# Bidirectional selective-scan block followed by a top-2 mixture of experts

A Trainium2 kernel in raw Bass, and a series of changes to it. Each change is traced through the code, then its result is given.

Two batches in two directions are processed as 256 units, each one state index `n` for a pair of 128-channel blocks over half the sequence. The vector engine runs the scans, GpSimd multiplies most of the scanned states into `hc`, and PE adds `hc` into the two `Y` banks by identity matmuls, `LAG` = 2 units behind. Projections, convolutions, gates and output blocks are slotted between units by `side_work` on PSUM banks 6 and 7. Banks are handed round by turns: `take` waits for `freed[p]` to reach the earlier turns, the producer raises `full[p]`, and the reader raises `freed[p]`. After the units the last four tiles get their logits, tokens are routed to their top two of eight experts, fetched by indirect DMA, and their results are added into `out`; every cross-engine order is an explicit semaphore.

## The inputs

The reference program's inputs, by name, type and shape:

~~~text
x: float32 [2, 1024, 256]
cond_8: float32 [2, 8]
L0_cond_W_base: float32 [256, 256]
L0_cond_b_base: float32 [256]
L0_cond_As: float32 [8, 16, 256]
L0_cond_Bs: float32 [8, 256, 16]
L0_attn_in_proj_w: float32 [1024, 256]
L0_attn_out_proj_w: float32 [256, 512]
L0_attn_conv_w_f: float32 [512, 4]
L0_attn_conv_b_f: float32 [512]
L0_attn_x_proj_w_f: float32 [48, 512]
L0_attn_dt_proj_w_f: float32 [512, 16]
L0_attn_dt_proj_b_f: float32 [512]
L0_attn_A_log_f: float32 [512, 16]
L0_attn_D_f: float32 [512]
L0_attn_conv_w_r: float32 [512, 4]
L0_attn_conv_b_r: float32 [512]
L0_attn_x_proj_w_r: float32 [48, 512]
L0_attn_dt_proj_w_r: float32 [512, 16]
L0_attn_dt_proj_b_r: float32 [512]
L0_attn_A_log_r: float32 [512, 16]
L0_attn_D_r: float32 [512]
L0_cond2_weight: float32 [8, 256, 256]
L0_cond2_mask: float32 [256, 256]
L0_cond2_bias: float32 [256]
L0_ffn_Wg: float32 [256, 8]
L0_ffn_bg: float32 [8]
L0_ffn_W1: float32 [8, 256, 1024]
L0_ffn_W2: float32 [8, 1024, 256]
L0_ffn_W3: float32 [8, 256, 1024]
~~~

## The kernel

This version passes the check below. Parts that the changes do not touch are left out, as marked.

~~~python
from contextlib import ExitStack
import numpy as np
import concourse.bass as bass
from concourse import mybir
F = mybir.dt.float32
I32 = mybir.dt.int32
U32 = mybir.dt.uint32
ALU = mybir.AluOpType
ACT = mybir.ActivationFunctionType
AX = mybir.AxisListType
NB, T, C = 2, 1024, 256
DI, NS, RK, KC = 512, 16, 16, 4
XD = RK + 2 * NS
E, H = 8, 1024
NTT = NB * T // 128
NT = (2 * NB * T + E * 127) // 128
PAD = KC - 1
NQ, NA = 2 * NB, 2 * NTT
TPB = T // 128
SL, TH = 64, T // 2
NU = NQ * SL
OWN_EVERY, OWN_AT = 4, 3
NR, ND, NH, NP, KD, LAG, EV, NW = 3, 3, 3, 3, 6, 2, 4, 3
def at(q, s):
    return q * SL + s
STEP_AT = {3: (0, 0, 1), 22: (0, 1, 0), 36: (0, 1, 1), 54: (1, 0, 0), at(1, 3): (1, 0, 1),
# ... lines 27 to 29 left out
CONV_SLOTS = {1: (24, 26, 30, 32, 38, 40, 44, 46),
              2: (at(1, 10), at(1, 12), at(1, 16), at(1, 18), at(1, 24), at(1, 26), at(1, 30), at(1, 32)),
              3: (at(1, 59), at(1, 61), at(2, 21), at(2, 23), at(2, 27), at(2, 29), at(2, 36), at(2, 38))}
CONV_AT = {9 + 2 * m_: (0, m_, 1) for m_ in range(4)}
CONV_AT |= {i: (q_, g // 2, g % 2) for q_, slots in CONV_SLOTS.items() for g, i in enumerate(slots)}
XD_AT = {19: (0, 1), 50: (1, 0), 52: (1, 1), at(1, 38): (2, 0), at(1, 40): (2, 1), at(2, 42): (3, 0), at(2, 44): (3, 1)}
AHEAD = 8
KEEP_AT = {i + AHEAD + 1: q_ for i, (q_, h_) in XD_AT.items() if h_}
X1_AT = {0: (0, 1, 0), 1: (0, 1, 1), 56: (1, 0, 0), 57: (1, 0, 1), 59: (1, 1, 0), 60: (1, 1, 1)}
IN_AT = {5 + m_: (0, m_, 1) for m_ in range(4)}
IN_AT |= {i: (1, k // 2, k % 2) for k, i in enumerate((62, 63, at(1, 1), at(1, 2), at(1, 5), at(1, 6), at(1, 8), at(1, 9)))}
GATE_AT = {at(1, 44): (0, 1, 0), at(1, 45): (0, 1, 1), at(1, 49): (0, 1, 2), at(1, 50): (0, 1, 3),
           at(2, 3): (0, 0, 0), at(2, 4): (0, 0, 1), at(2, 8): (0, 0, 2), at(2, 9): (0, 0, 3),
           at(3, 30): (1, 1, 0), at(3, 31): (1, 1, 1), at(3, 35): (1, 1, 2), at(3, 36): (1, 1, 3)}
GATES = list(GATE_AT.values())
LATE_AT = {at(2, 57): 0, at(2, 61): 1, at(3, 6): 2, at(3, 10): 3}
YG_AT = {g + 3: x for g, x in GATE_AT.items() if g + 3 < NU}
XT_AT = {at(1, 56): (0, 1), at(2, 15): (0, 0), at(3, 42): (1, 1), at(3, 55): (1, 0)}
XT_NO = {(0, 1): 2, (0, 0): 3, (1, 1): 4, (1, 0): 5}
OUT_AT = {at(1, 55): (0, 1, 0), at(1, 56): (0, 1, 1), at(2, 14): (0, 0, 0), at(2, 15): (0, 0, 1),
          at(3, 41): (1, 1, 0), at(3, 42): (1, 1, 1)}
TILE_AT = {at(2, 49): (0, 4), at(2, 53): (0, 5), at(2, 62): (0, 6), at(3, 2): (0, 7),
           at(3, 11): (0, 0), at(3, 15): (0, 1), at(3, 19): (0, 2), at(3, 23): (0, 3),
           at(3, 46): (1, 4), at(3, 50): (1, 5), at(3, 54): (1, 6), at(3, 58): (1, 7)}
TILES = list(TILE_AT.values()) + [(1, i) for i in range(4)]
TILE_NO = {x: k for k, x in enumerate(TILES)}
ROUTE = ["ed", "idx", "oh0", "oh1", "mm", "dn", "rc", "wt", "tot"] + [f"cs{e}" for e in range(E)] + [
# ... lines 57 to 59 left out
RT = {name: k + 1 for k, name in enumerate(ROUTE)}
def build(nc, d, out):
    ctx = ExitStack()
    with ctx:
        def sb(name, shape, dt=F):
            return ctx.enter_context(nc.sbuf_tensor(name, shape, dt))
        def sem(name):
            return ctx.enter_context(nc.semaphore("s_" + name))
        class Arena:
            def __init__(self, tensor):
                self.tensor, self.at = tensor, 0
# ... lines 71 to 78 left out
        Y = [ctx.enter_context(nc.psum_tensor(f"ps_y{j}", [128, TH], F)) for j in range(2)]
        DU = ctx.enter_context(nc.psum_tensor("ps_du", [128, TH], F))
        U = ctx.enter_context(nc.psum_tensor("ps_u", [128, TH], F))
        DE = [ctx.enter_context(nc.psum_tensor(f"ps_de{k}", [128, TH], F)) for k in range(2)]
        P2 = [ctx.enter_context(nc.psum_tensor(f"ps{i}", [128, 512], F)) for i in range(2)]
        PS = Y + [DU, U] + DE + P2
        X_dram = nc.dram_tensor("X_scratch", (NB * T, C), F, kind="Internal").ap()
        bc_dram = nc.dram_tensor("bc_scratch", (NB * 2, 2 * NS, T), F, kind="Internal").ap()
        arena = sb("arena", [128, 42 * T + 8 * PAD])
        am = Arena(arena)
        X = [am.view(2, T) for _ in range(NB)]
# ... lines 90 to 130 left out
        HB = [slice(0, 512), slice(512, 1024)]
# ... lines 132 to 157 left out
        l_w2 = [sem(f"l_w2_{k}") for k in range(NW)]
        l_xi = [sem(f"l_xi{k}") for k in range(3)]
        l_add = sem("l_add")
        W0, W1, WX, WL = 4 * 16, 9 * 16, 2 * 16, 4 * 16
        full = [sem(f"full{p}") for p in range(8)]
        freed = [sem(f"freed{p}") for p in range(8)]
        dv_bss, pe_wm, dv_wm, dv_An, ac_A, gp_dz, gp_pad, gp_dw = (
            sem(n) for n in ("bss", "pwm", "wm", "An", "A", "dz", "pad", "gdw"))
        ac_cv0, dv_cv, ac_xc, ac_cd, ac_sp, ac_se, ac_ln, gp_dt = (
            sem(n) for n in ("cv0", "cv", "xc", "cd", "sp", "se", "ln", "dt"))
        ac_dA, dv_du, gp_du, dv_u, gp_u, dv_sA, dv_sB, ac_hl, gp_hc, pe_y = (
            sem(n) for n in ("dA", "du", "gdu", "u", "gu_", "sA", "sB", "hl", "hc", "y"))
        dv_hc, dv_hl = sem("dhc"), sem("dhl")
        ac_dgD, pe_D, ac_ev = (sem(n) for n in ("dgD", "D", "ev"))
        ac_z = sem("z")
        ac_X, ac_XT, pe_lg, dv_mx, dv_lg = (sem(n) for n in ("X", "XT", "lg", "mx", "lgt"))
        dv_rt, ac_ex, pe_rx, gp_rw, pe_inv = (sem(n) for n in ("rt", "ex", "rx", "rw", "inv"))
        dv_xw, pe_tx, ac_xT, pe_gu, ac_sg, dv_hm, pe_yy, ac_yo = (
            sem(n) for n in ("xw", "tx", "xT", "gu", "sg", "hm", "yy", "yo"))
        def whole(t):
            return t[tuple(slice(None) for _ in t.shape)]
        def unit(i):
            q, s = divmod(i, SL)
            return q, s // 32, s // 16 % 2, s % 16
        def width_at(q, th, m):
            return (8 * q + 4 * th + m) % KD
        def own(i):
            return i % OWN_EVERY == OWN_AT
        def owned(i):
            return (i - OWN_AT) // OWN_EVERY + 1
        def cols_of(q, th):
            return slice(th * TH, th * TH + TH) if q % 2 == 0 else slice(T - th * TH - TH, T - th * TH)
        def nth_sum(q, th, m):
            return 8 * q + 4 * th + m + 1
        def has_x(e, q, m, h):
            if q == 0 and h == 0:
                e.wait_ge(ac_xc, m + 1)
            else:
                is_read(e, ("cv", q, m, 1 - h if q % 2 else h))
        def tile_buffers(b, i):
            return i % 2, stg[:, i % 2, 0, :], stg[:, i % 2, 1, :], stg[:, i % 2, 2, :]
        place, turns, taken, early_turns = {}, [0] * 8, [0] * 8, []
        def is_full(e, name):
            p, k = place[name]
            e.wait_ge(full[p], k)
            return p
        def is_read(e, name):
            p, k = place[name]
            e.wait_ge(freed[p], k)
        blk = ctx.enter_context(nc.Block())
        @blk.tensor
        def _(e):
            def take(name, banks):
                p = min(banks, key=lambda c: taken[c])
                taken[p] = len(place) + 1
                if turns[p]:
                    e.wait_ge(freed[p], turns[p])
                turns[p] += 1
                place[name] = (p, turns[p])
                return p
            def is_free(name):
                p, k = place[name]
                e.wait_ge(freed[p], k)
            early, both_side = [0, 1, 2, 3, 6, 7], [6, 7]
            def x1(b, h, m, banks):
# ... lines 223 to 225 left out
                for k in range(2):
                    t = e.matmul(PS[p][:, :], wmT[:, b, k, m * 128:m * 128 + 128], X[b][:, k, HB[h]],
                                 start=(k == 0), stop=(k == 1))
                t.then_inc(full[p], 1)
            def in_proj(b, m, h, banks):
                for mm_ in range(2):
                    is_free(("x1", b, mm_, h))
                p = take(("in", b, m, h), banks)
                for k in range(2):
                    t = e.matmul(PS[p][:, :], ipT[:, k, m * 128:m * 128 + 128], X[b][:, k, HB[h]],
                                 start=(k == 0), stop=(k == 1))
                t.then_inc(full[p], 1)
            def x_rows(q, h, banks, ks=(0, 1, 2, 3)):
                if ks[0] == 0:
# ... lines 240 to 245 left out
                if ks[-1] == 3:
                    t.then_inc(full[p], 1)
            def conv(q, m, h, ks, banks):
                if ks[0] == 0:
# ... lines 250 to 260 left out
            def step_width(q, th, m, banks):
                is_free(("xd", q, th))
                p = take(("dt", q, th, m), banks)
                e.matmul(PS[p][:, :], dtT[:, q % 2, m * 128:m * 128 + 128], xd[0:RK, HB[th]], start=True,
                         stop=True).then_inc(full[p], 1)
# ... lines 266 to 276 left out
            def gate(b, h, m, banks):
                p = take(("z", b, h, m), banks)
                for k in range(2):
                    t = e.matmul(PS[p][:, :], ipT[:, k, DI + m * 128:DI + m * 128 + 128], X[b][:, k, HB[h]],
                                 start=(k == 0), stop=(k == 1))
                t.then_inc(full[p], 1)
            def out_block(b, h, mo, banks, ks=(0, 1, 2, 3)):
                if ks[0] == 0:
                    take(("o", b, h, mo), banks)
                p = place["o", b, h, mo][0]
                for k in ks:
                    if (b, h) == (1, 0):
                        e.wait_ge(dv_lg, k + 1)
                    else:
                        is_free(("z", b, h, k))
                    t = e.matmul(PS[p][:, :], opT[:, k, mo * 128:mo * 128 + 128], ya[:, k, HB[h]],
                                 start=(k == 0), stop=(k == 3))
                if ks[-1] == 3:
                    t.then_inc(full[p], 1)
# ... lines 296 to 308 left out
            def tile_T(b, i, banks):
                sX = tile_buffers(b, i)[1]
                e.wait_ge(ac_X, TILE_NO[b, i] + 1)
                p = take(("XT", b, i), banks)
                for k in range(2):
                    t = e.transpose(PS[p][:, k * 128:k * 128 + 128], sX[:, k * 128:k * 128 + 128], ident[:, :])
                t.then_inc(full[p], 1)
            def tile_lg(b, i):
                sT, p = tile_buffers(b, i)[3], place["XT", b, i][0]
                e.wait_ge(ac_XT, TILE_NO[b, i] + 1)
                for k in range(2):
                    e.matmul(PS[p][:, 0:E], sT[:, k * 128:k * 128 + 128], wg[:, k, :], start=(k == 0), stop=False)
                e.matmul(PS[p][:, 0:E], ones_r, bgr, start=False, stop=True).then_inc(pe_lg, 1)
            def add(i):
                q, th, pr, n = unit(i)
                for j in range(2):
                    m = 2 * pr + j
                    if n == 0:
                        if i >= 16:
                            qe, the, pre, _ = unit(i - 16)
                            if qe == 3 and the:
                                e.wait_ge(dv_lg, 2 * pre + j + 1)
                            else:
                                e.wait_ge(ac_ev, nth_sum(qe, the, 2 * pre + j))
                        e.wait_ge(ac_dgD, i // 16 * 2 + j + 1)
                        has_x(e, q, m, th)
                        e.matmul(Y[j][:, :], diag[:, 2 + j, :], xc[q % 2][:, m, HB[th]], start=True,
                                 stop=False).then_inc(pe_D, 1)
                    if n == 5 + j and q % 2:
                        e.wait_ge(ac_ev, nth_sum(q - 1, 1 - th, m))
                        e.matmul(Y[j][:, :], ident[:, :], ya[:, m, cols_of(q, th)], start=False, stop=False)
                e.wait_ge(gp_hc, i + 1)
                if own(i):
                    e.wait_ge(dv_hc, owned(i))
                for j in range(2):
                    t = e.matmul(Y[j][:, :], ident[:, :], hc[:, i % NP, j, :], start=False, stop=(n == 15))
                t.then_inc(pe_y, 1)
# ... lines 346 to 373 left out
            for p in range(2):
                e.wait_ge(freed[p], turns[p])
            def side_work(i):
                side = both_side
                for w in range(2):
                    if i - w in STEP_AT:
                        q, th, pr = STEP_AT[i - w]
                        step_width(q, th, 2 * pr + w, side)
                if i in CONV_AT:
                    conv(*CONV_AT[i], (0, 1), side)
                if i - 1 in CONV_AT:
                    conv(*CONV_AT[i - 1], (2, 3), side)
                if i in XD_AT:
                    x_rows(*XD_AT[i], side, (0, 1))
                if i - 1 in XD_AT:
                    x_rows(*XD_AT[i - 1], side, (2, 3))
                if i in X1_AT:
                    x1(*X1_AT[i], side)
                if i in IN_AT:
                    in_proj(*IN_AT[i], side)
                if i in GATE_AT:
                    gate(*GATE_AT[i], side)
                if i in LATE_AT:
                    gate(1, 0, LATE_AT[i], side)
                if i in OUT_AT:
                    out_block(*OUT_AT[i], side, (0, 1))
                if i - 1 in OUT_AT:
                    out_block(*OUT_AT[i - 1], side, (2, 3))
                if i in TILE_AT:
                    tile(*TILE_AT[i], side)
                if i - 2 in TILE_AT:
                    tile_T(*TILE_AT[i - 2], side)
                if i - 4 in TILE_AT:
                    tile_lg(*TILE_AT[i - 4])
                if i >= NU - 2:
                    out_block(1, 0, i - NU + 2, side, (0, 1))
            def last_x2(i):
                cols = slice(i * 128, i * 128 + 128)
                p = take(("x2", 1, i), [2, 3, 6, 7])
                for w in range(2):
                    at_w = slice(w * C, w * C + C)
                    for k in range(2):
                        e.matmul(PS[p][:, at_w], X[1][:, k, cols], wbot[:, 1, k, :], start=(k == 0), stop=False)
                    e.matmul(PS[p][:, at_w], ones_r, bias2, start=False, stop=(w == 0))
                for k in range(2):
                    t = e.matmul(PS[p][:, C + k * 128:C + k * 128 + 128], X[1][:, k, cols], ident[:, :], start=False,
                                 stop=(k == 1))
                t.then_inc(full[p], 1)
            for i in range(NU + LAG):
                if i < NU:
                    side_work(i)
                if i >= LAG:
                    add(i - LAG)
            for k in (2, 3):
                for mo in range(2):
                    out_block(1, 0, mo, both_side, (k,))
            e.wait_ge(dv_sA, NU)
            e.wait_ge(dv_sB, NU)
            e.wait_ge(dv_hc, owned(NU - 1))
            for c in range(2):
                take(("xT2", c), [2 + c])
            for k in range(2):
                is_free(("o", 1, 0, k))
                for c in range(2):
                    t = e.matmul(PS[2 + c][:, :], wbot[:, 1, k, c * 128:c * 128 + 128], X[1][:, k, HB[0]],
                                 start=(k == 0), stop=(k == 1))
                    if k == 1:
                        t.then_inc(full[2 + c], 1)
            for i in range(4):
                p = take(("lg", i), [(4, 5, 0, 1)[i]])
                for c in range(2):
                    is_free(("xT2", c))
                    e.matmul(PS[p][:, 0:E], sTt[c][:, i * 128:i * 128 + 128], wg[:, c, :], start=(c == 0), stop=False)
                e.matmul(PS[p][:, 0:E], ones_r, bgr, start=False, stop=True).then_inc(full[p], 1)
            last_x2(0)
            def warm(n):
                for _ in range(n):
                    e.matmul(PS[5][:, :], ident[:, :], opT[:, 0:2, :].rearrange("p k o -> p (k o)"), start=True,
                             stop=True)
            mf = mm.rearrange("p a e -> p (a e)")
            e.wait_ge(dv_rt, RT["mm"])
            e.wait_ge(l_rc, 16)
            e.matmul(PS[1][:, 0:128], ones, mf, start=True, stop=True).then_inc(pe_rx, 1)
            e.matmul(PS[0][:, 0:128], triu, mf, start=True, stop=True).then_inc(pe_rx, 1)
            for i in range(1, 4):
                last_x2(i)
            for p in range(8):
                e.wait_ge(freed[p], turns[p])
            e.wait_ge(gp_rw, 1)
            for c in range(NA):
                if c % 8 == 0:
                    e.wait_ge(dv_rt, RT[f"hot{c // 8}"])
                t = e.matmul(PS[4][:, 0:2 * NT], hot[:, c, :], rhs[:, c, :, :].rearrange("p w i -> p (w i)"),
                             start=(c == 0), stop=(c == NA - 1))
            t.then_inc(pe_inv, 1)
            warm(4)
            def tx(i):
                e.wait_ge(dv_xw, i + 1)
                if i:
                    e.wait_ge(ac_xT, i)
                else:
                    e.wait_ge(dv_rt, RT["inv"])
                for k in range(2):
                    t = e.transpose(PS[4][:, k * 128:k * 128 + 128], xw[:, i % 2, k * 128:k * 128 + 128], ident[:, :])
                t.then_inc(pe_tx, 1)
# ... lines 479 to 511 left out
        def _(e):
            def x1(b, h):
                for m in range(2):
                    p = is_full(e, ("x1", b, m, h))
                    if m == 0:
                        is_full(e, ("x1", b, 1, h))
                    e.activation(X[b][:, m, HB[h]], PS[p][:, :], ACT.Identity, bias=bb[:, m:m + 1]).then_inc(freed[p], 1)
            def in_proj(b, m, h):
                p = is_full(e, ("in", b, m, h))
                if b:
                    for half in range(2):
                        is_full(e, ("cv", 1, m, half))
                e.activation(xp[:, m, PAD + h * 512:PAD + h * 512 + 512], PS[p][:, :], ACT.Copy).then_inc(freed[p], 1)
            def first_conv(m):
                is_read(e, ("in", 0, m, 0))
                e.activation(xc[0][:, m, HB[0]], xp[:, m, 0:TH], ACT.Identity, bias=cb[:, 0, m:m + 1],
                             scale=cw[:, 0, m, 0:1]).then_inc(ac_cv0, 1)
            def first_silu(m):
                e.wait_ge(dv_cv, 3 * (m + 1))
                e.activation(xc[0][:, m, HB[0]], xc[0][:, m, HB[0]], ACT.Silu).then_inc(ac_xc, 1)
            def conv_diag(q, m):
                if m >= 2 or q >= 1:
                    is_full(e, ("cv", q, m - 2, 1) if m >= 2 else ("cv", q - 1, m + 2, 1))
                for k in range(KC):
                    t = e.activation(cdiag[:, m % 2, k, :], ident[:, :], ACT.Copy, scale=cw[:, q % 2, m, k:k + 1])
                t.then_inc(ac_cd, 1)
# ... lines 538 to 546 left out
            def x_rows(q, h):
                p = is_full(e, ("xd", q, h))
                if q:
                    e.wait_ge(l_bc, 16 * q + 16)
                    for m in range(4):
                        is_full(e, ("dt", q - 1, 1, m))
                e.activation(xd[:, HB[h]], PS[p][0:XD, :], ACT.Copy).then_inc(freed[p], 1)
            def step_width(q, th, m):
                k = 8 * q + 4 * th + m
                if k >= KD:
                    e.wait_ge(ac_dA, 16 * ((k - KD) // 2) + 16)
                    e.wait_ge(gp_du if m % 2 else dv_du, (k - KD) // 2 + 1)
                p = is_full(e, ("dt", q, th, m))
                bias = dtb[:, q % 2, m:m + 1]
                e.activation(dt[:, width_at(q, th, m), :], PS[p][:, :], ACT.Relu, bias=bias).then_inc(ac_sp, 1)
                if k >= 2:
                    e.wait_ge(gp_dt, k - 1)
                e.activation(sc1[:, m % 2, :], PS[p][:, :], ACT.Abs, bias=bias).then_inc(freed[p], 1)
            def step_exp(q, th, pr):
                for j in range(2):
                    is_read(e, ("dt", q, th, 2 * pr + j))
                    e.activation(sc1[:, j, :], sc1[:, j, :], ACT.Exp, scale=-1.0).then_inc(ac_se, 1)
            def step_ln(q, th, pr):
                for j in range(2):
                    k = 8 * q + 4 * th + 2 * pr + j
                    e.wait_ge(ac_se, k + 1)
                    e.activation(sc1[:, j, :], sc1[:, j, :], ACT.Ln, bias=1.0).then_inc(ac_ln, 1)
            def gate(b, h, m):
                p = is_full(e, ("z", b, h, m))
                if (b, h) == (1, 0):
                    e.activation(zl[m], PS[p][:, :], ACT.Silu).then_inc(freed[p], 1)
                else:
                    e.activation(PS[p][:, :], PS[p][:, :], ACT.Silu).then_inc(ac_z, 1)
# ... lines 580 to 600 left out
            def keep_last(i):
                q, th, pr, n = unit(i)
                e.wait_ge(dv_sB, i + 1)
                j = 1 if own(i) else 0
                e.activation(hlast[:, 2 * pr + j:2 * pr + 2, n], hh[:, i % NH, j:2, TH - 1], ACT.Copy).then_inc(ac_hl, 1)
# ... lines 606 to 615 left out
            def tile(b, i):
                st, sX, sB, sT = tile_buffers(b, i)
                p = is_full(e, ("x2", b, i))
                if st < 2 and TILE_NO[b, i] >= 2:
                    e.wait_ge(l_st[st], 32 * (TILE_NO[b, i] // 2))
                e.activation(sX, PS[p][:, 0:C], ACT.Copy).then_inc(ac_X, 1)
            def tile_T(b, i):
                st, sX, sB, sT = tile_buffers(b, i)
                p = is_full(e, ("XT", b, i))
                if st < 2 and TILE_NO[b, i] >= 2:
                    e.wait_ge(pe_lg, TILE_NO[b, i] - 1)
                e.activation(sT, PS[p][:, 0:C], ACT.Copy).then_inc(ac_XT, 1)
            e.wait_ge(l_x0, WX)
            x1(0, 0)
            e.wait_ge(l_w, W1)
            e.activation(An[:, :, :, :], Al[:, :, :, :], ACT.Exp).then_inc(ac_A, 1)
            e.wait_ge(gp_pad, 1)
            e.wait_ge(l_dump, 16)
            for m in range(4):
                in_proj(0, m, 0)
                first_conv(m)
            for m in range(4):
                first_silu(m)
            x_rows(0, 0)
            for m in range(2):
                step_width(0, 0, m)
            step_exp(0, 0, 0)
            step_ln(0, 0, 0)
            for m in range(2):
                conv_diag(0, m)
            e.wait_ge(dv_An, 1)
            for i in range(NU):
                decay(i)
                if i >= 2 and unit(i - 2)[1] == 0:
                    keep_last(i - 2)
                if i >= EV and (i - EV) % 16 == 15 and i - EV < at(3, 32):
                    evac(i - EV)
                for w in range(2):
                    if i - 2 - w in STEP_AT:
                        q, th, pr = STEP_AT[i - 2 - w]
                        step_width(q, th, 2 * pr + w)
                if i - 4 in STEP_AT:
                    step_exp(*STEP_AT[i - 4])
# ... lines 659 to 686 left out
            e.wait_ge(l_late, WL)
            e.activation(sTt[0], PS[p][:, :], ACT.Identity, bias=b2c[:, 0:1]).then_inc(freed[p], 1)
            e.wait_ge(dv_rt, RT["ed"])
            e.activation(ed, ed, ACT.Exp).then_inc(ac_ex, 1)
            for i in range(4):
                p = is_full(e, ("x2", 1, i))
                e.activation(xc[0][:, i, 0:2 * C], PS[p][:, :], ACT.Copy).then_inc(freed[p], 1)
            def xT(i):
                e.wait_ge(pe_tx, i + 1)
                if i >= 2:
                    e.wait_ge(pe_gu, 4 * (i - 2) + 4)
                e.activation(xsT[:, i % 2, :, :].rearrange("p k t -> p (k t)"), PS[4][:, 0:C], ACT.Copy).then_inc(ac_xT, 1)
            def silu_gu(i, c):
                e.wait_ge(pe_gu, 4 * i + 2 * c + 1)
                if i:
                    e.wait_ge(dv_hm, 2 * (i - 1) + c + 1)
                e.activation(sg[:, c, :], PS[c][:, :], ACT.Silu).then_inc(ac_sg, 1)
            def y_out(i):
                e.wait_ge(pe_yy, i + 1)
                if i >= 3:
                    e.wait_ge(l_add, 16 * (i - 2))
                e.activation(yo[:, i % 3, :], PS[7][:, 0:C], ACT.Copy).then_inc(ac_yo, 1)
# ... lines 709 to 718 left out
        def _(e):
            def first_conv(m, k):
                if k == 1:
                    e.wait_ge(ac_cv0, m + 1)
                else:
                    e.wait_ge(dv_cv, 3 * m + k - 1)
                acc = xc[0][:, m, HB[0]]
                e.scalar_tensor_tensor(acc, xp[:, m, k:k + TH], cw[:, 0, m, k:k + 1], acc, ALU.mult,
                                       ALU.add).then_inc(dv_cv, 1)
            def second_weights(b):
                p = is_full(e, ("wb", b))
                e.tensor_tensor(wbot[:, b, :, :].rearrange("p k o -> p (k o)"), X[1][:, 0, 0:512], PS[p][:, :],
                                ALU.mult).then_inc(freed[p], 1)
            def du(i):
                q, th, pr, n = unit(i)
# ... lines 734 to 737 left out
                e.tensor_tensor(DU[:, :], dt[:, width_at(q, th, 2 * pr), :], xc[q % 2][:, 2 * pr, HB[th]],
                                ALU.mult).then_inc(dv_du, 1)
            def u(i):
                turn = i // 2
# ... lines 742 to 746 left out
                e.wait_ge(l_ring[turn % NR], 32 * (turn // NR + 1))
                e.tensor_tensor(U[:, :], DU[:, :], ring[:, turn % NR, 0, i % 2, :], ALU.mult).then_inc(dv_u, 1)
            def scans(i):
                q, th, pr, n = unit(i)
# ... lines 751 to 755 left out
                if th:
                    e.wait_ge(ac_hl, 32 * q + (x + 1 if x >= NH else 32 + x - NH + 1))
                elif x >= NH:
                    e.wait_ge(ac_hl, 32 * q + x - NH + 1)
                e.tensor_tensor_scan(hh[:, i % NH, 1, :], DE[i % 2][:, :], uA[:, i // 2 % 2, i % 2, :],
                                     hlast[:, 2 * pr + 1, n:n + 1] if th else 0.0, ALU.mult, ALU.add).then_inc(dv_sA, 1)
                e.wait_ge(dv_u, i + 1)
                e.tensor_tensor_scan(U[:, :] if own(i) else hh[:, i % NH, 0, :], dA[:, i % ND, :], U[:, :],
                                     hlast[:, 2 * pr, n:n + 1] if th else 0.0, ALU.mult, ALU.add).then_inc(dv_sB, 1)
            def own_product(i):
                q, th, pr, n = unit(i)
# ... lines 767 to 770 left out
                if i >= NP:
                    e.wait_ge(pe_y, i - NP + 1)
                e.tensor_tensor(hc[:, i % NP, 0, :], U[:, :], ring[:, turn % NR, 1, i % 2, :], ALU.mult).then_inc(dv_hc, 1)
            def gated(b, h, m):
                p = place["z", b, h, m][0]
                e.wait_ge(ac_z, GATES.index((b, h, m)) + 1)
                e.wait_ge(ac_ev, nth_sum(2 * b + 1, 1 - h, m))
                e.tensor_tensor(ya[:, m, HB[h]], ya[:, m, HB[h]], PS[p][:, :], ALU.mult).then_inc(freed[p], 1)
            def last_gated(m):
                e.wait_ge(pe_y, at(3, 32 + 16 * (m // 2) + 16))
                is_read(e, ("z", 1, 0, m))
                e.tensor_tensor(ya[:, m, HB[0]], Y[m % 2][:, ::-1], zl[m], ALU.mult).then_inc(dv_lg, 1)
            def out_block(b, h, mo):
                p = is_full(e, ("o", b, h, mo))
                e.wait_ge(l_x, 16 * XT_NO[b, h])
                e.tensor_tensor(X[b][:, mo, HB[h]], PS[p][:, :], X[b][:, mo, HB[h]], ALU.add).then_inc(freed[p], 1)
            def tile(b, i):
                st, sX, sB, sT = tile_buffers(b, i)
                p = place["x2", b, i][0]
                e.wait_ge(ac_X, TILE_NO[b, i] + 1)
                if st < 2 and TILE_NO[b, i] >= 2:
                    e.wait_ge(l_st[st], 32 * (TILE_NO[b, i] // 2))
                e.tensor_tensor(sB, PS[p][:, C:2 * C], sX, ALU.add).then_inc(freed[p], 1)
            def tile_top(b, i):
                tt = b * TPB + i
                p = place["XT", b, i][0]
                e.wait_ge(pe_lg, TILE_NO[b, i] + 1)
                e.max(mx[:, tt, :], PS[p][:, 0:E]).then_inc(dv_mx, 1)
                e.wait_ge(dv_mx, TILE_NO[b, i] + 1)
                e.max_index(mi[:, tt, :], mx[:, tt, :], PS[p][:, 0:E]).then_inc(freed[p], 1)
            def small_work(i):
                if i in YG_AT:
                    gated(*YG_AT[i])
                if i - 2 in OUT_AT:
                    out_block(*OUT_AT[i - 2])
                if i - 2 in TILE_AT:
                    tile(*TILE_AT[i - 2])
                if i - 4 in TILE_AT:
                    tile_top(*TILE_AT[i - 4])
                if i == at(3, 50):
                    for m in range(2):
                        last_gated(m)
            e.wait_ge(l_w0, W0)
            for b in range(NB):
                e.tensor_scalar(bss[:, b, :], bst[:, :], wrep[:, b:b + 1], 2.0, ALU.mult, ALU.mult).then_inc(dv_bss, 1)
            for b in range(NB):
                e.wait_ge(pe_wm, b + 1)
                e.tensor_tensor(wmT[:, b, :, :], PS[b][:, :].rearrange("p (k o) -> p k o", k=2), wbT[:, :, :],
                                ALU.add).then_inc(dv_wm, 1)
            e.wait_ge(ac_A, 1)
            e.tensor_scalar(An[:, :, :, :], An[:, :, :, :], -1.0, None, ALU.mult).then_inc(dv_An, 1)
            for m in range(4):
                for k in range(1, KC):
                    first_conv(m, k)
            for b in range(NB):
                second_weights(b)
            for p in range(2, 4):
                if early_turns[p]:
                    e.wait_ge(freed[p], early_turns[p])
            for i in range(NU):
                if i % 16 == 0:
                    du(i)
                u(i)
                scans(i)
                if own(i):
                    own_product(i)
                small_work(i)
            for m in range(2, 4):
                last_gated(m)
            for mo in range(2):
                out_block(1, 0, mo)
            p = is_full(e, ("xT2", 1))
            e.wait_ge(l_late, WL)
            e.tensor_scalar(sTt[1], PS[p][:, :], b2c[:, 1:2], None, ALU.add).then_inc(freed[p], 1)
            for i in range(4):
                p = is_full(e, ("lg", i))
                e.max(mx[:, TPB + i, :], PS[p][:, 0:E]).then_inc(dv_mx, 1)
                e.wait_ge(dv_mx, TILE_NO[1, i] + 1)
                e.max_index(mi[:, TPB + i, :], mx[:, TPB + i, :], PS[p][:, 0:E]).then_inc(freed[p], 1)
            def after(name):
                e.wait_ge(dv_rt, RT[name])
            def column(v, n):
                return v.rearrange("p (a o) -> p a o", o=1).to_broadcast([128, NA, n])
            for i in range(4, TPB):
                is_read(e, ("XT", 1, i))
            for i in range(4):
                is_read(e, ("lg", i))
            e.tensor_tensor(ed, mx[:, :, 1], mx[:, :, 0], ALU.subtract).then_inc(dv_rt, 1)
            e.tensor_copy(idxf, mi[:, :, 0:2]).then_inc(dv_rt, 1)
            after("idx")
            e.wait_ge(l_rc, 16)
            e.tensor_tensor(oh0, iot, idxf[:, :, 0:1].to_broadcast([128, NTT, E]), ALU.is_equal).then_inc(dv_rt, 1)
            e.tensor_tensor(oh1, iot, idxf[:, :, 1:2].to_broadcast([128, NTT, E]), ALU.is_equal).then_inc(dv_rt, 1)
            after("oh1")
            e.tensor_tensor(mm, oh0, oh1, ALU.add).then_inc(dv_rt, 1)
            e.wait_ge(ac_ex, 1)
            e.tensor_scalar(dn, ed, 1.0, None, ALU.add).then_inc(dv_rt, 1)
            after("dn")
            e.reciprocal(wt[:, 0, :], dn).then_inc(dv_rt, 1)
            after("rc")
            e.tensor_tensor(wt[:, 1, :], ed, wt[:, 0, :], ALU.mult).then_inc(dv_rt, 1)
            e.wait_ge(pe_rx, 1)
            e.tensor_copy(tot.rearrange("p a e -> p (a e)"), PS[1][:, 0:128]).then_inc(dv_rt, 1)
            after("tot")
            for k in range(E):
                e.tensor_tensor_scan(cs[:, :, k], ones[:, 0:NTT], tot[:, :, k], 0.0, ALU.mult, ALU.add).then_inc(dv_rt, 1)
            after(f"cs{E - 1}")
            e.tensor_scalar(cf, cs[:, NTT - 1, :], 127.0, None, ALU.add).then_inc(dv_rt, 1)
            after("cf")
            e.tensor_copy(tli[:, :], cf).then_inc(dv_rt, 1)
            after("tli")
            e.tensor_scalar(tli[:, :], tli[:, :], 7, None, ALU.arith_shift_right).then_inc(dv_rt, 1)
            after("sh")
            e.tensor_copy(tl, tli[:, :]).then_inc(dv_rt, 1)
            after("tl")
            e.tensor_tensor_scan(tend, ones[:, 0:E], tl, 0.0, ALU.mult, ALU.add).then_inc(dv_rt, 1)
            after("tend")
            e.tensor_tensor(tst, tend, tl, ALU.subtract).then_inc(dv_rt, 1)
# ... lines 889 to 893 left out
            after("eif")
            e.tensor_scalar(eid[:, :], eif, -1.0, None, ALU.add).then_inc(dv_rt, 1)
            e.tensor_scalar(bse, tst, 128.0, None, ALU.mult).then_inc(dv_rt, 1)
            e.tensor_tensor(pa, cs, tot, ALU.subtract).then_inc(dv_rt, 1)
            after("pa0")
# ... lines 899 to 903 left out
            after("pa2")
            e.tensor_tensor(pt, oh0, pa, ALU.mult).then_inc(dv_rt, 1)
            after("pt0")
            e.tensor_reduce(posf[:, 0, :], pt, AX.X, ALU.add).then_inc(dv_rt, 1)
            after("pos0")
            e.tensor_tensor(pt, oh1, pa, ALU.mult).then_inc(dv_rt, 1)
            after("pt1")
            e.tensor_reduce(posf[:, 1, :], pt, AX.X, ALU.add).then_inc(dv_rt, 1)
            after("pos1")
            e.tensor_copy(posi[:, :], posf.rearrange("p s a -> p (s a)")).then_inc(dv_rt, 1)
            after("posi")
            e.tensor_scalar(loi[:, :], posi[:, :], 127, None, ALU.bitwise_and).then_inc(dv_rt, 1)
            e.tensor_scalar(hii[:, :], posi[:, :], 7, None, ALU.arith_shift_right).then_inc(dv_rt, 1)
            after("hi")
            e.tensor_copy(lof, loi[:, :]).then_inc(dv_rt, 1)
# ... lines 919 to 922 left out
            after("hit")
            e.tensor_tensor(rhs[:, :, 0, :], hit, column(ids, NT), ALU.mult).then_inc(dv_rt, 1)
            for c in range(0, NA, 8):
                e.tensor_tensor(hot[:, c:c + 8, :], lane.rearrange("p (o e) -> p o e", o=1).to_broadcast([128, 8, 128]),
# ... lines 927 to 929 left out
            after("inv")
            e.tensor_scalar(tokf, inv[:, 0, :], -1.0, None, ALU.add).then_inc(dv_rt, 1)
            e.scalar_tensor_tensor(desf, inv[:, 0, :], 0.0, dump[:, 0:1].to_broadcast([128, NT]), ALU.is_equal,
                                   ALU.mult).then_inc(dv_rt, 1)
            after("des0")
            e.tensor_tensor(desf, tokf, desf, ALU.add).then_inc(dv_rt, 1)
            e.tensor_scalar(tok[:, :], tokf, 0.0, None, ALU.max).then_inc(dv_rt, 1)
            after("des1")
            e.tensor_copy(dest[:, :], desf).then_inc(dv_rt, 1)
            def scale(i):
                e.wait_ge(l_xi[i % 3], 16 * (i // 3 + 1))
                if i >= 2:
                    e.wait_ge(pe_tx, i - 1)
                e.tensor_scalar(xw[:, i % 2, :], xi[:, i % 3, :], inv[:, 1, i:i + 1], None, ALU.mult).then_inc(dv_xw, 1)
            def hidden(i, c):
                e.wait_ge(pe_gu, 4 * i + 2 * c + 2)
                e.wait_ge(ac_sg, 2 * i + c + 1)
                if i >= 2:
                    e.wait_ge(pe_yy, i - 1)
                e.tensor_tensor(hT[:, i % 2, 4 * c:4 * c + 4, :].rearrange("p k t -> p (k t)"), PS[2 + c][:, :],
                                sg[:, c, :], ALU.mult).then_inc(dv_hm, 1)
            scale(0)
            for i in range(NT):
# ... lines 953 to 957 left out
        def _(e):
            def step_width(q, th, m):
                k = 8 * q + 4 * th + m
                e.wait_ge(ac_sp, k + 1)
                e.wait_ge(ac_ln, k + 1)
                w = dt[:, width_at(q, th, m), :]
                e.tensor_tensor(w, w, sc1[:, m % 2, :], ALU.add).then_inc(gp_dt, 1)
            def du(turn):
# ... lines 966 to 969 left out
                if turn:
                    e.wait_ge(gp_u, turn)
                e.tensor_tensor(duA, dt[:, width_at(q, th, m), :], xc[q % 2][:, m, HB[th]], ALU.mult).then_inc(gp_du, 1)
            def u(turn):
                if turn % 8 == 0:
                    du(turn)
                e.wait_ge(gp_du, turn // 8 + 1)
                e.wait_ge(l_ring[turn % NR], 32 * (turn // NR + 1))
                if turn >= 2:
                    e.wait_ge(dv_sA, 2 * turn - 2)
                e.tensor_tensor(uA[:, turn % 2, :, :], duA.rearrange("p (o t) -> p o t", o=1).to_broadcast([128, 2, TH]),
                                ring[:, turn % NR, 0, :, :], ALU.mult).then_inc(gp_u, 1)
            def product(i):
                turn = i // 2
                e.wait_ge(dv_sA if own(i) else dv_sB, i + 1)
                e.wait_ge(l_ring[turn % NR], 32 * (turn // NR + 1))
                if i >= NP:
                    e.wait_ge(pe_y, i - NP + 1)
                if own(i):
                    e.tensor_tensor(hc[:, i % NP, 1, :], hh[:, i % NH, 1, :], ring[:, turn % NR, 1, i % 2, :],
                                    ALU.mult).then_inc(gp_hc, 1)
                    return
                c = ring[:, turn % NR, 1, i % 2, :].rearrange("p (o t) -> p o t", o=1).to_broadcast([128, 2, TH])
                e.tensor_tensor(hc[:, i % NP, :, :], hh[:, i % NH, :, :], c, ALU.mult).then_inc(gp_hc, 1)
            e.memset(xp[:, 0, PAD:PAD + C], 0.0).then_inc(gp_dz, 1)
            e.memset(xp[:, :, 0:PAD], 0.0)
            e.memset(xp[:, :, PAD + T:], 0.0).then_inc(gp_pad, 1)
            e.wait_ge(l_w, W1)
            e.tensor_tensor(dgw, ident[:, :].rearrange("p (o f) -> p o f", o=1).to_broadcast([128, NB * E, 128]),
                            condb[:, :, :].rearrange("p b (g o) -> p (b g) o", o=1).to_broadcast([128, NB * E, 128]),
                            ALU.mult).then_inc(gp_dw, 1)
            for m in range(2):
                step_width(0, 0, m)
# ... lines 1003 to 1011 left out
            def column(v, n):
                return v.rearrange("p (a o) -> p a o", o=1).to_broadcast([128, NA, n])
            e.wait_ge(dv_rt, RT["hit"])
            e.tensor_tensor(rhs[:, :, 1, :], hit, column(wt.rearrange("p s a -> p (s a)"), NT),
                            ALU.mult).then_inc(gp_rw, 1)
            e.wait_ge(dv_rt, RT["des"])
            for k in range(2 + 4):
                e.wait_ge(l_st[k], 32 * (6 if k < 2 else 1))
            def fetch(i):
                if i >= 3:
                    e.wait_ge(dv_xw, i - 2)
                e.indirect_dma_start(xi[:, i % 3, :], None, X_dram,
                                     bass.IndirectOffsetOnAxis(tok[:, i:i + 1], 0)).then_inc(l_xi[i % 3], 16)
            def add_out(i):
                e.wait_ge(ac_yo, i + 1)
                e.wait_ge(l_add, 16 * i) if i else e.wait_ge(l_dump, 16)
                e.indirect_dma_start(out, bass.IndirectOffsetOnAxis(dest[:, i:i + 1], 0), yo[:, i % 3, :], None,
                                     compute_op=ALU.add).then_inc(l_add, 16)
# ... lines 1030 to 1130 left out
def layout(i):
# ... lines 1132 to 1145 left out
    def both(k, fn):
        return ca(np.stack([fn(f[f"L0_attn_{k}_f"]), fn(f[f"L0_attn_{k}_r"])], axis=1))
# ... lines 1148 to 1164 left out
    ids = np.tile(np.arange(NB * T, dtype=np.float32).reshape(NTT, 128).T + 1, (1, 2))
# ... lines 1166 to 1172 left out
def kernel(**inputs):
# ... lines 1174 to 1178 left out
    d = {k: nc.dram_tensor("in_" + k, a.shape, mybir.dt.from_np(a.dtype), kind="ExternalInput").ap()
         for k, a in arrays.items()}
    out = nc.dram_tensor("out_x", (NB * T + 128, C), F, kind="ExternalOutput").ap()
# ... lines 1182 to 1186 left out
~~~

## The check

Each version is built for the chip and then run in the instruction-level simulator with its race detector on. The run must end, and the outputs must be finite and agree with the reference within bounds. A version can fail by a data race (a PSUM bank conflict among them), a semaphore race, a deadlock, NaN or inf, wrong values, a read of memory that it has not written, or a refusal by the build. The simulator fills memory that was never written with NaN and refuses most reads of bytes that still belong to an earlier tile.

## Change 1, to the kernel above

This one passes the check and is taken as given; a later change starts from it.

~~~diff
--- before.py
+++ after.py
@@ -170,7 +170,7 @@
         dv_hc, dv_hl = sem("dhc"), sem("dhl")
         ac_dgD, pe_D, ac_ev = (sem(n) for n in ("dgD", "D", "ev"))
         ac_z = sem("z")
-        ac_X, ac_XT, pe_lg, dv_mx, dv_lg = (sem(n) for n in ("X", "XT", "lg", "mx", "lgt"))
+        ac_X, ac_XT, pe_lg, dv_mx, dv_top, dv_lg = (sem(n) for n in ("X", "XT", "lg", "mx", "top", "lgt"))
         dv_rt, ac_ex, pe_rx, gp_rw, pe_inv = (sem(n) for n in ("rt", "ex", "rx", "rw", "inv"))
         dv_xw, pe_tx, ac_xT, pe_gu, ac_sg, dv_hm, pe_yy, ac_yo = (
             sem(n) for n in ("xw", "tx", "xT", "gu", "sg", "hm", "yy", "yo"))
~~~

## Change 2, to the kernel above

~~~diff
--- before.py
+++ after.py
@@ -817,13 +817,12 @@
                 e.wait_ge(pe_wm, b + 1)
                 e.tensor_tensor(wmT[:, b, :, :], PS[b][:, :].rearrange("p (k o) -> p k o", k=2), wbT[:, :, :],
                                 ALU.add).then_inc(dv_wm, 1)
-            e.wait_ge(ac_A, 1)
-            e.tensor_scalar(An[:, :, :, :], An[:, :, :, :], -1.0, None, ALU.mult).then_inc(dv_An, 1)
             for m in range(4):
                 for k in range(1, KC):
                     first_conv(m, k)
-            for b in range(NB):
-                second_weights(b)
+            second_weights(0)
+            e.wait_ge(ac_A, 1)
+            e.tensor_scalar(An[:, :, :, :], An[:, :, :, :], -1.0, None, ALU.mult).then_inc(dv_An, 1)
             for p in range(2, 4):
                 if early_turns[p]:
                     e.wait_ge(freed[p], early_turns[p])
@@ -982,6 +981,8 @@
             def product(i):
                 turn = i // 2
                 e.wait_ge(dv_sA if own(i) else dv_sB, i + 1)
+                if i == 0:
+                    is_full(e, ("wb", NB - 1))
                 e.wait_ge(l_ring[turn % NR], 32 * (turn // NR + 1))
                 if i >= NP:
                     e.wait_ge(pe_y, i - NP + 1)
~~~

The change moves the vector engine's negation of `An` behind `first_conv` and `second_weights(0)`, calls `second_weights` there for batch 0 only, and adds a wait for `("wb", NB - 1)` to `product`. Two things are to be checked: whether `wbot[:, 1, :, :]` is written before any matmul reads it, and whether `freed[p]` of the `("wb", 1)` bank reaches every count waited for.

`second_weights(b)` is the only printed writer of `wbot`, and it now runs for batch 0 alone. `wbot[:, 1, :, :]` is therefore never written, though the `xT2` matmuls and `last_x2` read it. The moved negation is harmless: `ac_A` is raised before `in_proj`, and `dv_An` still comes ahead of the unit loop.

The turn of `("wb", 1)` counts in `turns[p]`. `second_weights(1)` raised `freed[p]` once for it, ahead of unit 0. The `is_full` added to `product` waits for `full[p]`, which PE raises, and increments nothing, so `freed[p]` stays one short.

Every bank is taken again: 6 and 7 by `both_side`, 2 and 3 by `xT2`, 4, 5, 0 and 1 by `lg`. Such a `take` waits for `turns[p]`, a count that no remaining instruction brings. The release is missed earlier still: ahead of the units PE waits for `freed` of banks 0 and 1 and the vector engine for that of banks 2 and 3, and the scans of the first units read banks 4 and 5 as `DE`, whose writer has to wait for the release. The run parks there, ahead of any read of `wbot[:, 1, :, :]`, and the other engines park behind it.

Verdict: it deadlocks.

Result: the version deadlocked.

~~~text
DeadlockException: Deadlock detected!
simulate(): machine quiescent with 25 timeline(s) still parked — deadlock:
  core 0 I-10695: parked on SemWait { wait: SyncWait { sync_type: semaphore, id: 167, ant_name: Some("s_sB"), wait_mode: sem_ge_imm, wait_value: Some(2), wait_reg: None }, receive_overhead_ns: 8 }
  core 0 I-12765: parked on SemWait { wait: SyncWait { sync_type: semaphore, id: 142, ant_name: Some("s_freed5"), wait_mode: sem_ge_imm, wait_value: Some(1), wait_reg: None }, receive_overhead_ns: 0 }
  core 0 I-136: parked on DeviceAcquire { device: Engine { engine: PE, component: WAIT_STAGE }, role: OTHER, parts: DeviceParts { mask: 65535, mode: 0 } }
[cut]
~~~

## Change 3, on top of change 1

~~~diff
--- before.py
+++ after.py
@@ -417,7 +417,7 @@
                     e.matmul(PS[p][:, at_w], ones_r, bias2, start=False, stop=(w == 0))
                 for k in range(2):
                     t = e.matmul(PS[p][:, C + k * 128:C + k * 128 + 128], X[1][:, k, cols], ident[:, :], start=False,
-                                 stop=(k == 1))
+                                 stop=True)
                 t.then_inc(full[p], 1)
             for i in range(NU + LAG):
                 if i < NU:
@@ -439,12 +439,13 @@
                                  start=(k == 0), stop=(k == 1))
                     if k == 1:
                         t.then_inc(full[2 + c], 1)
+            take("lg", [4])
             for i in range(4):
-                p = take(("lg", i), [(4, 5, 0, 1)[i]])
                 for c in range(2):
                     is_free(("xT2", c))
-                    e.matmul(PS[p][:, 0:E], sTt[c][:, i * 128:i * 128 + 128], wg[:, c, :], start=(c == 0), stop=False)
-                e.matmul(PS[p][:, 0:E], ones_r, bgr, start=False, stop=True).then_inc(full[p], 1)
+                    e.matmul(PS[4][:, i * E:i * E + E], sTt[c][:, i * 128:i * 128 + 128], wg[:, c, :], start=(c == 0),
+                             stop=False)
+                e.matmul(PS[4][:, i * E:i * E + E], ones_r, bgr, start=False, stop=True).then_inc(pe_lg, 1)
             last_x2(0)
             def warm(n):
                 for _ in range(n):
@@ -843,18 +844,19 @@
             e.wait_ge(l_late, WL)
             e.tensor_scalar(sTt[1], PS[p][:, :], b2c[:, 1:2], None, ALU.add).then_inc(freed[p], 1)
             for i in range(4):
-                p = is_full(e, ("lg", i))
-                e.max(mx[:, TPB + i, :], PS[p][:, 0:E]).then_inc(dv_mx, 1)
+                e.wait_ge(pe_lg, TILE_NO[1, i] + 1)
+                lg = PS[4][:, i * E:i * E + E]
+                e.max(mx[:, TPB + i, :], lg).then_inc(dv_mx, 1)
                 e.wait_ge(dv_mx, TILE_NO[1, i] + 1)
-                e.max_index(mi[:, TPB + i, :], mx[:, TPB + i, :], PS[p][:, 0:E]).then_inc(freed[p], 1)
+                e.max_index(mi[:, TPB + i, :], mx[:, TPB + i, :], lg).then_inc(freed[4] if i == 3 else dv_top, 1)
             def after(name):
                 e.wait_ge(dv_rt, RT[name])
             def column(v, n):
                 return v.rearrange("p (a o) -> p a o", o=1).to_broadcast([128, NA, n])
             for i in range(4, TPB):
                 is_read(e, ("XT", 1, i))
-            for i in range(4):
-                is_read(e, ("lg", i))
+            e.wait_ge(dv_top, 3)
+            is_read(e, "lg")
             e.tensor_tensor(ed, mx[:, :, 1], mx[:, :, 0], ALU.subtract).then_inc(dv_rt, 1)
             e.tensor_copy(idxf, mi[:, :, 0:2]).then_inc(dv_rt, 1)
             after("idx")
~~~

The change puts the last four tiles' logits side by side in `PS[4]`, signals them through `pe_lg`, `dv_top` and `freed[4]`, and sets `stop=True` on both identity matmuls of `last_x2`. Two things are to be checked: whether each tile's logits stay intact in `PS[4]` until `e.max_index` has read them, and whether the counts of `pe_lg`, `dv_top` and `freed[4]` match their waits.

`take("lg", [4])` waits once for bank 4, after which PE issues three matmuls per tile into eight columns each, columns 0 to 31 in all. `start=(c == 0)` of a later tile clears the bank's written bits but not its data, so a finished tile keeps its bytes. Between tiles PE waits only for `is_free(("xT2", c))`, already met by the first tile; nothing makes it wait for the vector engine.

`TILE_NO[1, i]` is 12 to 15. `pe_lg` gets 12 increments from `tile_lg` and four here, against waits for 13 to 16. `dv_top` gets three against a wait for 3, and `freed[4]` one for the single `take`. The counts match.

`pe_lg` at 13, however, covers tile 0 only. `e.max` then reads columns 0 to 7 of `PS[4]` while PE may still write columns 8 to 31. The Trainium skill's PSUM page makes that a collision: one bank and quadrant, disjoint columns included.

Setting `stop=True` on both changes only the flag of the first identity matmul. That page gives `last_mm` no effect on silicon, and PE reaches `last_x2` only after the logits.

Verdict: it fails with a data race.

Result: the version failed with a data race.

~~~text
PsumBankConflict: PSUM bank conflict (core 0): DVE READ(ps_de0) and the earlier PE WRITE(ps_de0) both use PSUM bank 4, partitions 0-31, and nothing orders them: the earlier instruction is PE instruction #1003 and engine DVE is only synchronized with PE instructions through #995. Two engines may not access one 2048-byte PSUM bank within the same 32-partition quadrant at the same time, reads included and whether or not their bytes overlap (here partitions 0-127 on PE and 0-127 on DVE): the bank is one single-ported RAM per partition and the hardware does not arbitrate. On trn2 the NEFF runs to completion and NRT reports TRAINIUM_NC_ERROR_TYPE_PSUM_COLLISION (NRT_EXEC_COMPLETED_WITH_ERR, code 1004), a colliding read can return corrupted data and a colliding Activation or DVE write is mostly dropped; measured for every pairing of a PE write, an Activation read or write and a DVE read or write in one block, clean across quadrants and across banks. Order the two with a semaphore wait, or put them on different banks. (neuron-cc's scheduler fences such pairs, in a pass concourse does not run; Tile serializes the accesses to each PSUM bank.)
[cut]
~~~

## Change 4, to the kernel above

~~~diff
--- before.py
+++ after.py
@@ -445,7 +445,6 @@
                     is_free(("xT2", c))
                     e.matmul(PS[p][:, 0:E], sTt[c][:, i * 128:i * 128 + 128], wg[:, c, :], start=(c == 0), stop=False)
                 e.matmul(PS[p][:, 0:E], ones_r, bgr, start=False, stop=True).then_inc(full[p], 1)
-            last_x2(0)
             def warm(n):
                 for _ in range(n):
                     e.matmul(PS[5][:, :], ident[:, :], opT[:, 0:2, :].rearrange("p k o -> p (k o)"), start=True,
@@ -455,10 +454,11 @@
             e.wait_ge(l_rc, 16)
             e.matmul(PS[1][:, 0:128], ones, mf, start=True, stop=True).then_inc(pe_rx, 1)
             e.matmul(PS[0][:, 0:128], triu, mf, start=True, stop=True).then_inc(pe_rx, 1)
-            for i in range(1, 4):
+            for i in range(4):
                 last_x2(i)
             for p in range(8):
                 e.wait_ge(freed[p], turns[p])
+            warm(3)
             e.wait_ge(gp_rw, 1)
             for c in range(NA):
                 if c % 8 == 0:
~~~

The change moves `last_x2(0)` behind the two matmuls on `mf`, next to the other three calls, and adds `warm(3)` before the wait on `gp_rw`. Two things are to be checked: whether the waits on `dv_rt`, `ac_ex` and the `x2` banks can all be met in the new order, and whether `PS[5]` has no pending reader when `warm(3)` writes it.

`RT["mm"]` is 5. The vector engine gets there from the four `lg` banks, whose matmuls stand ahead of both positions of the call, and from `l_rc`; the steps `ed` to `mm` use nothing of `x2`. The scalar engine waits for `RT["ed"]`, raises `ac_ex`, and only afterwards waits for `("x2", 1, 0)`. So PE's wait for `mm` depends on nothing behind it, and `dn`, which needs `ac_ex`, is free too.

No `take` lies between the old and new position, so the calls get the same banks out of 2, 3, 6 and 7. Their earlier turns are released by the two `sTt` writes and by `out_block(1, 0, mo)`, none of which needs `x2`. Each new turn is released by one copy into `xc[0]`.

`warm(3)` writes all 512 columns of `PS[5]`. The last turn there is `("lg", 1)`, released by its `e.max_index`, and the loop directly before it waits for `freed[p]` at `turns[p]` on all eight banks. The following matmuls write `PS[4]`, and `warm(4)` then overwrites all of `PS[5]` with `start=True`; `ident` and `opT` are only read.

Verdict: it passes the check.

Result: the version passed the check.
